# Two-branch cross-attention kernel in raw Bass: hand-placed semaphores over five engines, overlaid SBUF buffers, split float32r matmuls

A Trainium2 kernel in raw Bass, reviewed for correctness before it was run.

## The reference

~~~python
import numpy as np
import jax
import jax.numpy as jnp
def _softmax(x, axis=-1):
    return jax.nn.softmax(x, axis=axis)
def _gelu(x):
    return jax.nn.gelu(x, approximate=True)
def _silu(x):
    return jax.nn.silu(x)
def _sigmoid(x):
    return jax.nn.sigmoid(x)
def _layernorm(x, axis=-1, eps=1e-05):
    m = jnp.mean(x, axis=axis, keepdims=True)
    v = jnp.var(x, axis=axis, keepdims=True)
    return (x - m) / jnp.sqrt(v + eps)
def _scatter_add(tgt, idx, src, axis=0):
    return tgt.at[idx].add(src)
def _segment_sum(src, seg, n):
    return jax.ops.segment_sum(src, seg, n)
kernel_name = 'mk_xattn_seq_d1_seqx_r2_f32fa6'
def setup_inputs(seed: int=0):
    np.random.seed(seed)
    _w = jnp.asarray
    def _rec_inputs():
        import jax
        import jax.numpy as jnp
        _rk = jax.random.key(seed)
        x = -0.0001548 + 1 * jax.random.normal(jax.random.fold_in(_rk, 1), (2, 2048, 640), jnp.float32)
        _lenS = 2048 - jax.random.randint(jax.random.fold_in(_rk, 7), (2,), 0, max(1, 2048 // 4) + 1, jnp.int32)
        _lenS2 = 128 - jax.random.randint(jax.random.fold_in(_rk, 8), (2,), 0, max(1, 128 // 4) + 1, jnp.int32)
        _ctx_768P = jax.random.normal(jax.random.fold_in(_rk, 11), (2, 16, 384), jnp.float32)
        _ctx_768c = jax.random.dirichlet(jax.random.fold_in(_rk, 511), 0.3 * jnp.ones((16,), jnp.float32), (2, 128))
        _ctx_768t = jnp.einsum('bsk,bkd->bsd', _ctx_768c, _ctx_768P)
        _ctx_768t = _ctx_768t * jax.lax.rsqrt(jnp.mean(jnp.square(_ctx_768t)) + 1e-12) * 0.953939
        ctx_768 = 0.00141353 + 0.998943 * (_ctx_768t + 0.3 * jax.random.normal(jax.random.fold_in(_rk, 611), (2, 128, 384), jnp.float32))
        return (x, ctx_768)
    x, ctx_768 = _rec_inputs()
    def _L0_xattn_setup():
        import jax, jax.numpy as jnp
        import numpy as np
        HEADS = 8
        NUM_TOKENS = 4
        CROSS_ATTENTION_DIM = 384
        def _mha(q, k, v, heads=HEADS):
            B, Sq, H = q.shape
            Sk = k.shape[1]
            d = H // heads
            qh = q.reshape(B, Sq, heads, d).transpose(0, 2, 1, 3)
            kh = k.reshape(B, Sk, heads, d).transpose(0, 2, 1, 3)
            vh = v.reshape(B, Sk, heads, d).transpose(0, 2, 1, 3)
            scores = jnp.einsum('bhqd,bhkd->bhqk', qh, kh) * jnp.asarray(d, q.dtype) ** (-0.5)
            probs = jax.nn.softmax(scores, axis=-1)
            out = jnp.einsum('bhqk,bhkd->bhqd', probs, vh)
            return out.transpose(0, 2, 1, 3).reshape(B, Sq, H)
        key = jax.random.key(seed)
        ks = jax.random.split(key, 10)
        B, S, H, CAD, T = (4, 512, 640, CROSS_ATTENTION_DIM, NUM_TOKENS)
        sc = 0.02
        return {'hidden_states': jax.random.normal(ks[0], (B, S, H), jnp.float32), 'encoder_hidden_states': jax.random.normal(ks[1], (B, 77 + T, CAD), jnp.float32), 'Wq': jax.random.normal(ks[2], (H, H), jnp.float32) * sc, 'Wk': jax.random.normal(ks[3], (CAD, H), jnp.float32) * sc, 'Wv': jax.random.normal(ks[4], (CAD, H), jnp.float32) * sc, 'Wq_ca': jax.random.normal(ks[5], (T, H), jnp.float32) * sc, 'Wk_ca': jax.random.normal(ks[6], (CAD, H), jnp.float32) * sc, 'Wv_ca': jax.random.normal(ks[7], (CAD, H), jnp.float32) * sc, 'Wout': jax.random.normal(ks[8], (H, H), jnp.float32) * sc, 'b_out': jnp.zeros((H,), jnp.float32)}
    _L0_xattn_all = _L0_xattn_setup()
    _L0_xattn_in = {k: v for k, v in _L0_xattn_all.items() if k in ('Wq', 'Wk', 'Wv', 'Wq_ca', 'Wk_ca', 'Wv_ca', 'Wout', 'b_out')}
    del _L0_xattn_all
    return {'x': x, 'ctx_768': ctx_768, 'L0_xattn_Wq': _L0_xattn_in['Wq'], 'L0_xattn_Wk': _L0_xattn_in['Wk'], 'L0_xattn_Wv': _L0_xattn_in['Wv'], 'L0_xattn_Wq_ca': _L0_xattn_in['Wq_ca'], 'L0_xattn_Wk_ca': _L0_xattn_in['Wk_ca'], 'L0_xattn_Wv_ca': _L0_xattn_in['Wv_ca'], 'L0_xattn_Wout': _L0_xattn_in['Wout'], 'L0_xattn_b_out': _L0_xattn_in['b_out']}
def reference(x, ctx_768, L0_xattn_Wq, L0_xattn_Wk, L0_xattn_Wv, L0_xattn_Wq_ca, L0_xattn_Wk_ca, L0_xattn_Wv_ca, L0_xattn_Wout, L0_xattn_b_out):
    import jax
    import jax.numpy as jnp
    def _L0_xattn_ref(hidden_states, encoder_hidden_states, Wq, Wk, Wv, Wq_ca, Wk_ca, Wv_ca, Wout, b_out):
        import jax, jax.numpy as jnp
        import numpy as np
        HEADS = 8
        NUM_TOKENS = 4
        CROSS_ATTENTION_DIM = 384
        def _mha(q, k, v, heads=HEADS):
            B, Sq, H = q.shape
            Sk = k.shape[1]
            d = H // heads
            qh = q.reshape(B, Sq, heads, d).transpose(0, 2, 1, 3)
            kh = k.reshape(B, Sk, heads, d).transpose(0, 2, 1, 3)
            vh = v.reshape(B, Sk, heads, d).transpose(0, 2, 1, 3)
            scores = jnp.einsum('bhqd,bhkd->bhqk', qh, kh) * jnp.asarray(d, q.dtype) ** (-0.5)
            probs = jax.nn.softmax(scores, axis=-1)
            out = jnp.einsum('bhqk,bhkd->bhqd', probs, vh)
            return out.transpose(0, 2, 1, 3).reshape(B, Sq, H)
        residual = hidden_states
        unet_size = residual.shape[1]
        end_pos = encoder_hidden_states.shape[1] - NUM_TOKENS
        enc = encoder_hidden_states[:, :end_pos, :]
        ca = encoder_hidden_states[:, end_pos:, :]
        query = hidden_states @ Wq
        keyt = enc @ Wk
        valt = enc @ Wv
        hs = _mha(query, keyt, valt)
        ca_q1 = jnp.einsum('btc,th->bch', ca, Wq_ca)
        indices = np.linspace(0, CROSS_ATTENTION_DIM - 1, unet_size).astype(np.int64)
        ca_q1 = ca_q1[:, indices, :]
        ca_hs1 = _mha(ca_q1, residual, residual)
        ca_q2 = ca_hs1 @ Wq
        ca_k2 = ca @ Wk_ca
        ca_v2 = ca @ Wv_ca
        ca_hs2 = _mha(ca_q2, ca_k2, ca_v2)
        out = hs + ca_hs2
        out = out @ Wout + b_out
        out = out + residual
        return out
    x = _L0_xattn_ref(x, ctx_768, L0_xattn_Wq, L0_xattn_Wk, L0_xattn_Wv, L0_xattn_Wq_ca, L0_xattn_Wk_ca, L0_xattn_Wv_ca, L0_xattn_Wout, L0_xattn_b_out)
    return x
_drawn_inputs = setup_inputs
def setup_inputs(seed=0):
    import zlib
    import numpy as np
    out = dict(_drawn_inputs(seed))
    spreads = {'L0_xattn_b_out': (0.0, 0.1)}
    factors = {'L0_xattn_Wq': 7.813, 'L0_xattn_Wk': 7.767, 'L0_xattn_Wq_ca': 8.0, 'L0_xattn_Wk_ca': 8.0}
    for name, (base, spread) in spreads.items():
        noise = np.random.default_rng([zlib.crc32(name.encode()), seed]).standard_normal(out[name].shape)
        drawn = base * np.exp(spread * noise) if base else spread * noise
        out[name] = jnp.asarray(drawn.astype(out[name].dtype))
    for name, factor in factors.items():
        out[name] = (out[name] * factor).astype(out[name].dtype)
    return out
~~~

## The kernel

A first version; none has passed the check yet.

The kernel computes both attention branches, the output projection, the bias and the residual in one launch, looping over the two batches. It folds `Wq` into the keys and `Wout` into the values. It evaluates the second branch only for its 384 distinct query rows, and expands the result to 2048 rows with a selection matmul. The `scores` and `output` products run as float32r high and low halves with three matmuls each. Semaphores with running targets order the five engines, and short-lived buffers share SBUF.

~~~python
import numpy as np
import concourse.bass as bass
from concourse import mybir
from contextlib import ExitStack
F32, F32R = mybir.dt.float32, mybir.dt.float32r
ALU, ACT, AX = mybir.AluOpType, mybir.ActivationFunctionType, mybir.AxisListType
P = 128
B, S, H = 2, 2048, 640
NH, D = 8, 80
CAD = 384
NT = 4
NK = P - NT
SCALE = float(D) ** -0.5
TILES = S // P
KT = H // P
CT = CAD // P
SETS, R = 2, 4
SW = R * NK
BANK = 512
SLOTS = 32
HALF = H // 2
def gather_pairs():
    index = np.linspace(0, CAD - 1, S).astype(np.int64)
    assert (index == (np.arange(S) * (CAD - 1)) // (S - 1)).all()
    return [(i, c) for i in range(TILES)
            for c in range(index[i * P] // P, index[i * P + P - 1] // P + 1)]
def build(nc, x, ctx_in, wq, wk, wv, wqca, wkca, wvca, wout, bout, out):
    pairs = gather_pairs()
    ctx = ExitStack()
    with ctx:
        def sb(name, shape, dt=F32):
            return ctx.enter_context(nc.sbuf_tensor(name, shape, dt))
        def sem(name):
            return ctx.enter_context(nc.semaphore(name))
        ident = sb("ident", [P, P])
        headmask = sb("headmask", [P, KT, NH])
        wca = sb("wca", [P, KT, NH, NT])
        sel = sb("sel", [P, len(pairs), P])
        kv = sb("kv", [D + 1, NH, 2, P])
        wh = sb("wh", [D + 1, NH, H])
        mm_hi = sb("mm_hi", [P, KT * SETS * BANK], F32R)
        mm_lo = sb("mm_lo", [P, KT * SETS * BANK], F32R)
        wk2 = sb("wk2", [P, KT, NH, NT])
        xin = sb("xin", [P, 2, H])
        xb = sb("xb", [P, 4, R, D + 1])
        negmax = sb("negmax", [P, 2, NH])
        top = sb("top", [P, 2, NH])
        sums = sb("sums", [P, 2, NH])
        rinv = sb("rinv", [P, TILES, NH])
        gs = sb("gs", [P, 2, NH, SLOTS])
        as_ = sb("as_", [P, CT, NH, SLOTS])
        aT = sb("aT", [P, SETS, CAD], F32R)
        gk = sb("gk", [P, 4, P], F32R)
        mraw = sb("mraw", [P, CT, NH])
        rl = sb("rl", [P, CT, NH])
        s2 = sb("s2", [P, CT * NH, NT])
        e2 = sb("e2", [P, CT * NH, NT])
        m2 = sb("m2", [P, CT * NH])
        l2 = sb("l2", [P, CT * NH])
        r2 = sb("r2", [P, CT * NH])
        p2 = sb("p2", [P, CT, NH * NT])
        p2x = sb("p2x", [P, TILES, NH, NT])
        with nc.sbuf_tensor("ex", [P, TILES, NH, NK], F32) as ex:
            pass
        with (nc.sbuf_tensor("wq_in", [P, KT, H], F32) as wq_in, nc.sbuf_tensor("wkv_in", [P, 4, CT, H], F32) as wkv_in,
              nc.sbuf_tensor("ctx_tok", [P, CAD], F32) as ctx_tok, nc.sbuf_tensor("ctxT", [P, CT, P], F32) as ctxT,
              nc.sbuf_tensor("ones_row", [1, P], F32) as ones_row, nc.sbuf_tensor("wqca_in", [NT, H], F32) as wqca_in):
            pass
        reserve_ex = sb("reserve_ex", [P, TILES * NH * NK])
        with nc.sbuf_tensor("hs1", [P, CT, NH, D], F32) as hs1:
            pass
        with nc.sbuf_tensor("e", [P, R, CAD], F32) as e:
            pass
        xT_hi = sb("xT_hi", [P, 2, KT, P], F32R)
        xT_lo = sb("xT_lo", [P, 2, KT, P], F32R)
        with nc.sbuf_tensor("gT", [P, SETS, S], F32R) as gT:
            pass
        with nc.sbuf_tensor("hs1T", [P, CT, KT, P], F32) as hs1T:
            pass
        probs = sb("probs", [P, 2, NH, P])
        pT_hi = sb("pT_hi", [P, 2, NH, P], F32R)
        pT_lo = sb("pT_lo", [P, 2, NH, P], F32R)
        res = sb("res", [P, 2, H])
        PS = ctx.enter_context(nc.psum_tensor("PS", [P, 8, BANK], F32))
        def flat(first, banks=2):
            return PS[:, first:first + banks, :].rearrange("p b n -> p (b n)")
        def scores_of(u):
            return PS[:, 4 + 2 * u:6 + 2 * u, :]
        def g_of(u):
            return scores_of(u)[:, :, SW:SW + R * NT].rearrange("p s (r t) -> p s r t", r=R)
        def mm(half):
            return half[:, :].rearrange("p (k s n) -> p k s n", k=KT, s=SETS)
        def vw(half):
            return half[:, :].rearrange("p (h f n) -> p h f n", h=NH, f=2)
        def nsum_of(h):
            return wh[:, :, :].rearrange("p h n -> p (h n)")[:, h * CAD:(h + 1) * CAD]
        consts_in, sel_made, mask_made, gs_set = sem("consts_in"), sem("sel_made"), sem("mask_made"), sem("gs_set")
        ident0, ident_made = sem("ident0"), sem("ident_made")
        wca_ps, wca_made = sem("wca_ps"), sem("wca_made")
        ctx_in_s, wkv_in_s, wq_in_s, wout_in_s = sem("ctx_loaded"), sem("wkv_loaded"), sem("wq_loaded"), sem("wout_loaded")
        ctxT_ps, ctxT_made, as_hi, as_made = sem("ctxT_ps"), sem("ctxT_made"), sem("as_hi"), sem("as_made")
        wqT_ps, wqT_made = sem("wqT_ps"), sem("wqT_made")
        kv_ps, kv_made = sem("kv_ps"), sem("kv_made")
        mm_ps, mmh_made, mml_made = sem("mm_ps"), sem("mmh_made"), sem("mml_made")
        x_in = [sem("x_in0"), sem("x_in1")]
        xT_ps, xTh_made, xTl_made = sem("xT_ps"), sem("xTh_made"), sem("xTl_made")
        sc_ps, top_made, negmax_made, exp_made = sem("sc_ps"), sem("top_made"), sem("negmax_made"), sem("exp_made")
        gs_hi, gs_made, gT_ps, gT_made = sem("gs_hi"), sem("gs_made"), sem("gT_ps"), sem("gT_made")
        rinv_made = sem("rinv_made")
        vw_ps, vwh_made, vwl_made = sem("vw_ps"), sem("vwh_made"), sem("vwl_made")
        aT_ps, aT_made = sem("aT_ps"), sem("aT_made")
        mx_ps, mx_made, asm_hi, asm_made = sem("mx_ps"), sem("mx_made"), sem("asm_hi"), sem("asm_made")
        xb_in = [sem(f"xb_in{k}") for k in range(4)]
        gk_made, sT_ps, e_made, pv_done, ns_made = sem("gk_made"), sem("sT_ps"), sem("e_made"), sem("pv_done"), sem("ns_made")
        nT_ps, rl_made, hs1_made, hT_ps, hT_made = sem("nT_ps"), sem("rl_made"), sem("hs1_made"), sem("hT_ps"), sem("hT_made")
        s2_ps, m2_made, s2_made, e2_made = sem("s2_ps"), sem("m2_made"), sem("s2_made"), sem("e2_made")
        l2_made, r2_made, p2_made, p2x_ps, p2x_made = sem("l2_made"), sem("r2_made"), sem("p2_made"), sem("p2x_ps"), sem("p2x_made")
        probs_made, pT_ps, pTh_made, pTl_made = sem("probs_made"), sem("pT_ps"), sem("pTh_made"), sem("pTl_made")
        out_ps, res_made = sem("out_ps"), sem("res_made")
        stored = [sem("stored0"), sem("stored1")]
        block = ctx.enter_context(nc.Block())
        x_rows = x.rearrange("b s n -> (b s) n")
        out_rows = out.rearrange("b s n -> (b s) n")
        @block.sync
        def _(sp):
            sp.dma_start(wqca_in[:, :], wqca).then_inc(consts_in, 16)
            sp.wait_ge(mask_made, 3)
            sp.dma_start(kv[D:D + 1, 0, 1, :], ones_row[:, :]).then_inc(consts_in, 16)
            with sp.Fori(0, B) as b:
                sp.wait_ge(probs_made, b * TILES)
                sp.dma_start(ctx_tok[:, :], ctx_in.rearrange("b t n -> (b t) n")[bass.ds(b * P, P), :]).then_inc(ctx_in_s, 16)
                for n, w in enumerate((wk, wkca, wv, wvca)):
                    sp.dma_start(wkv_in[:, n], w.rearrange("(c p) n -> p c n", p=P)).then_inc(wkv_in_s, 16)
                sp.dma_start(wq_in[:, :, :], wq.rearrange("(j p) n -> p j n", p=P)).then_inc(wq_in_s, 16)
                def load_x(i, u):
                    sp.dma_start(xin[:, u, :], x_rows[bass.ds(b * S + i * P, P), :]).then_inc(x_in[u], 16)
                sp.wait_ge(res_made, b * TILES)
                load_x(0, 0)
                load_x(1, 1)
                with sp.Fori(1, TILES // 2) as ni:
                    i = ni * 2
                    for u in range(2):
                        sp.wait_ge(xT_ps, b * TILES + i + (u - 1))
                        load_x(i + u, u)
                sp.wait_ge(mm_ps, (b + 1) * KT * SETS)
                sp.dma_start(wh[0:D, :, :], wout.rearrange("(h d) n -> d h n", d=D)).then_inc(wout_in_s, 16)
                sp.dma_start(wh[D:D + 1, 0, :], bout.rearrange("(a n) -> a n", a=1)).then_inc(wout_in_s, 16)
                for s in range(SETS):
                    def load_xb(kt, k):
                        sp.dma_start(xb[:, k, :, 0:D],
                                     x_rows[bass.ds(b * S + kt * P, P), s * R * D:(s + 1) * R * D]
                                     .rearrange("p (r d) -> p r d", r=R)).then_inc(xb_in[k], 16)
                    for k in range(4):
                        if s:
                            sp.wait_ge(pv_done, b * 128 + 52 + 4 * k)
                        load_xb(k, k)
                    with sp.Fori(1, TILES // 4) as nkt:
                        kt = nkt * 4
                        for k in range(4):
                            sp.wait_ge(pv_done, b * 128 + s * 64 + kt * 4 + (4 * k - 12))
                            load_xb(kt + k, k)
                sp.wait_ge(xT_ps, (b + 1) * TILES)
                load_x(0, 0)
                load_x(1, 1)
                def store(i, u):
                    sp.wait_ge(res_made, b * TILES + i + 1)
                    sp.dma_start(out_rows[bass.ds(b * S + i * P, P), :], res[:, u, :]).then_inc(stored[u], 16)
                with sp.Fori(0, TILES // 2 - 1) as ni:
                    i = ni * 2
                    for u in range(2):
                        store(i + u, u)
                        load_x(i + (u + 2), u)
                for u in range(2):
                    store(TILES - 2 + u, u)
            for u in range(2):
                sp.wait_ge(stored[u], B * TILES // 2 * 16)
        @block.gpsimd
        def _(pool):
            nc.gpsimd.memset(ident[:, :], 0.0).then_inc(ident0, 1)
            nc.gpsimd.memset(headmask[:, :, :], 1.0).then_inc(ident0, 1)
            pool.wait_ge(ident0, 2)
            nc.gpsimd.affine_select(out=ident[:, :], in_=ident[:, :], compare_op=ALU.not_equal, fill=1.0, base=0,
                                    pattern=[[-1, P]], channel_multiplier=1).then_inc(ident_made, 1)
            nc.gpsimd.affine_select(out=headmask[:, :, :], in_=headmask[:, :, :], compare_op=ALU.is_ge, fill=0.0, base=0,
                                    pattern=[[P, KT], [-D, NH]], channel_multiplier=1).then_inc(ident0, 1)
            pool.wait_ge(ident0, 3)
            nc.gpsimd.affine_select(out=headmask[:, :, :], in_=headmask[:, :, :], compare_op=ALU.is_gt, fill=0.0, base=D,
                                    pattern=[[-P, KT], [D, NH]], channel_multiplier=-1).then_inc(mask_made, 1)
            nc.gpsimd.memset(ones_row[:, :], 1.0).then_inc(mask_made, 1)
            pool.wait_ge(mask_made, 2)
            nc.gpsimd.memset(ones_row[:, NK:P], 0.0).then_inc(mask_made, 1)
            nc.gpsimd.memset(sel[:, :, :], 1.0).then_inc(sel_made, 1)
            pool.wait_ge(sel_made, 1)
            for n, (i, c) in enumerate(pairs):
                base = (CAD - 1) * P * i - (S - 1) * P * c
                nc.gpsimd.affine_select(out=sel[:, n, :], in_=sel[:, n, :], compare_op=ALU.is_ge, fill=0.0, base=base,
                                        pattern=[[CAD - 1, P]], channel_multiplier=-(S - 1)).then_inc(sel_made, 1)
            pool.wait_ge(sel_made, 1 + len(pairs))
            for n, (i, c) in enumerate(pairs):
                base = (CAD - 1) * P * i - (S - 1) * P * c
                nc.gpsimd.affine_select(out=sel[:, n, :], in_=sel[:, n, :], compare_op=ALU.is_gt, fill=0.0,
                                        base=(S - 1) - base, pattern=[[-(CAD - 1), P]],
                                        channel_multiplier=S - 1).then_inc(sel_made, 1)
            with pool.Fori(0, B) as b:
                pool.wait_ge(p2x_made, b + 1)
                def normalise(i, u):
                    nc.gpsimd.tensor_tensor(probs[:, u, :, 0:NK], ex[:, bass.ds(i, 1)].rearrange("p a h k -> p (a h) k"),
                                            rinv[:, bass.ds(i, 1), :].rearrange("p a h -> p (a h)").unsqueeze(2)
                                            .broadcast_to([P, NH, NK]), ALU.mult)
                    nc.gpsimd.tensor_copy(probs[:, u, :, NK:P], p2x[:, bass.ds(i, 1)].rearrange("p a h k -> p (a h) k"))\
                        .then_inc(probs_made, 1)
                normalise(0, 0)
                normalise(1, 1)
                with pool.Fori(1, TILES // 2) as ni:
                    i = ni * 2
                    for u in range(2):
                        pool.wait_ge(pT_ps, b * TILES + i + (u - 1))
                        normalise(i + u, u)
        @block.scalar
        def _(act):
            with act.Fori(0, B) as b:
                for h in range(NH):
                    act.wait_ge(wqT_ps, b * NH + h + 1)
                    nc.scalar.activation(wh[0:D, h, :], flat(2 * (h % 2))[0:D, 0:H], ACT.Copy).then_inc(wqT_made, 1)
                for n in range(KT * SETS):
                    act.wait_ge(mm_ps, b * KT * SETS + n + 1)
                    nc.scalar.activation(mm(mm_hi)[:, n // 2, n % 2, 0:SW].rearrange("p (r k) -> p r k", r=R),
                                         PS[:, n % 4, :].rearrange("p (r k) -> p r k", r=R)[:, :, 0:NK],
                                         ACT.Copy).then_inc(mmh_made, 1)
                def xT(i, u, ring=True):
                    act.wait_ge(xT_ps, b * TILES + i + 1)
                    if ring:
                        act.wait_ge(sc_ps, b * TILES + i + (-1))
                    nc.scalar.activation(xT_hi[:, u].rearrange("p k n -> p (k n)"), flat(0)[:, 0:H],
                                         ACT.Copy).then_inc(xTh_made, 1)
                def soft(i, u):
                    act.wait_ge(negmax_made, b * TILES + i + 1)
                    for h in range(NH):
                        last = nc.scalar.activation(
                            ex[:, bass.ds(i, 1), h, :].rearrange("p a k -> p (a k)"),
                            scores_of(u)[:, h // R, (h % R) * NK:(h % R + 1) * NK], ACT.Exp,
                            bias=negmax[:, u, h:h + 1], scale=SCALE, accum_out=sums[:, u, h:h + 1])
                    last.then_inc(exp_made, 1)
                def g(i):
                    act.wait_ge(gT_ps, b * TILES + i + 1)
                    nc.scalar.activation(gT[:, :, bass.ds(i * P, P)], PS[:, 2, 0:SETS * P].rearrange("p (s n) -> p s n", s=SETS),
                                         ACT.Copy).then_inc(gT_made, 1)
                xT(0, 0, False)
                xT(1, 1, False)
                soft(0, 0)
                with act.Fori(0, TILES // 2 - 1) as ni:
                    i = ni * 2 + 1
                    for v in range(2):
                        xT(i + (v + 1), v)
                        soft(i + v, 1 - v)
                        g(i + (v - 1))
                soft(TILES - 1, 1)
                g(TILES - 2)
                g(TILES - 1)
                for n in range(2 * NH):
                    act.wait_ge(vw_ps, b * 2 * NH + n + 1)
                    nc.scalar.activation(vw(mm_hi)[:, n // 2, n % 2, :], PS[:, n % 4, 0:HALF], ACT.Copy).then_inc(vwh_made, 1)
                act.wait_ge(aT_ps, b * 3 + 1)
                nc.scalar.activation(aT[:, 0, :], PS[:, 4, 0:CAD], ACT.Copy).then_inc(aT_made, 1)
                for s in range(SETS):
                    act.wait_ge(aT_ps, b * 3 + 2 + s)
                    nc.scalar.activation(aT[:, s, :], PS[:, s, 0:CAD], ACT.Copy).then_inc(aT_made, 1)
                for s in range(SETS):
                    def key_exps(kt, first=False):
                        for r in range(R):
                            act.wait_ge(sT_ps, b * 128 + s * 64 + kt * 4 + (r + 1))
                            if not first:
                                act.wait_ge(pv_done, b * 128 + s * 64 + kt * 4 + (r - 3))
                            nc.scalar.activation(e[:, r, :], PS[:, 4 + r, 0:CAD], ACT.Exp, scale=SCALE).then_inc(e_made, 1)
                    key_exps(0, s == 0)
                    with act.Fori(1, TILES) as kt:
                        key_exps(kt)
                for c in range(CT):
                    act.wait_ge(hT_ps, b * CT + c + 1)
                    nc.scalar.activation(hs1T[:, c].rearrange("p k n -> p (k n)"), flat((6, 0, 2)[c])[:, 0:H],
                                         ACT.Copy).then_inc(hT_made, 1)
                act.wait_ge(s2_made, b + 1)
                nc.scalar.activation(e2[:, :, :], s2[:, :, :], ACT.Exp, scale=SCALE).then_inc(e2_made, 1)
                def pT(i, u, ring=True):
                    act.wait_ge(pT_ps, b * TILES + i + 1)
                    if ring:
                        act.wait_ge(out_ps, b * TILES + i + (-1))
                    nc.scalar.activation(pT_hi[:, u].rearrange("p h n -> p (h n)"), flat(2 * u), ACT.Copy).then_inc(pTh_made, 1)
                pT(0, 0, False)
                pT(1, 1, False)
                with act.Fori(1, TILES // 2) as ni:
                    i = ni * 2
                    for u in range(2):
                        pT(i + u, u)
        @block.vector
        def _(dve):
            nc.vector.memset(gs[:, :, :, :], 0.0).then_inc(gs_set, 1)
            nc.vector.memset(as_[:, :, :, :], 0.0).then_inc(gs_set, 1)
            nc.vector.memset(xb[:, :, :, :], 1.0).then_inc(gs_set, 1)
            dve.wait_ge(gs_set, 1)
            nc.vector.memset(gs[:, :, :, 16:18], 1.0).then_inc(gs_set, 1)
            dve.wait_ge(wca_ps, 1)
            dve.wait_ge(mask_made, 3)
            for j in range(KT):
                last = nc.vector.tensor_tensor(wca[:, j], PS[:, 0, j * NT:(j + 1) * NT].unsqueeze(1).broadcast_to([P, NH, NT]),
                                               headmask[:, j, :].unsqueeze(2).broadcast_to([P, NH, NT]), ALU.mult)
            last.then_inc(wca_made, 1)
            with dve.Fori(0, B) as b:
                dve.wait_ge(ctxT_ps, b + 1)
                nc.vector.tensor_copy(ctxT[:, :, :].rearrange("p c n -> p (c n)"), PS[:, 0, 0:CAD]).then_inc(ctxT_made, 1)
                dve.wait_ge(ctxT_made, b + 1)
                dve.wait_ge(gs_set, 4)
                def as_half(c, lo):
                    return as_[:, c, :, 0:16].rearrange("p h (a l t) -> p h a l t", a=2, l=2)[:, :, :, lo, :]
                def ca(c):
                    return ctxT[:, c, NK:P].unsqueeze(1).unsqueeze(1).broadcast_to([P, NH, 2, NT])
                for c in range(CT):
                    nc.vector.tensor_copy(as_half(c, 0).bitcast(F32R), ca(c)).then_inc(as_hi, 1)
                dve.wait_ge(as_hi, (b + 1) * CT)
                for c in range(CT):
                    nc.vector.tensor_tensor(as_half(c, 1).bitcast(F32R), ca(c), as_half(c, 0), ALU.subtract).then_inc(as_made, 1)
                for n in range(4):
                    dve.wait_ge(kv_ps, b * 4 + n + 1)
                    nc.vector.tensor_copy(kv[0:D, 2 * n:2 * n + 2].rearrange("p h a n -> p (h a n)"),
                                          PS[0:D, 4 + n, :]).then_inc(kv_made, 1)
                dve.wait_ge(wca_made, 1)
                for n in range(KT * SETS):
                    j, s = n // 2, n % 2
                    ps = PS[:, n % 4, :].rearrange("p (r k) -> p r k", r=R)
                    dve.wait_ge(mmh_made, b * KT * SETS + n + 1)
                    nc.vector.tensor_tensor(mm(mm_lo)[:, j, s, 0:SW].rearrange("p (r k) -> p r k", r=R), ps[:, :, 0:NK],
                                            mm(mm_hi)[:, j, s, 0:SW].bitcast(F32).rearrange("p (r k) -> p r k", r=R), ALU.subtract)
                    nc.vector.tensor_copy(wk2[:, j, s * R:(s + 1) * R, :], ps[:, :, NK:P]).then_inc(mml_made, 1)
                for s in range(SETS):
                    nc.vector.tensor_copy(mm(mm_hi)[:, :, s, SW:BANK], wca[:, :, s * R:(s + 1) * R, :].rearrange("p k r t -> p k (r t)"))\
                        .then_inc(mml_made, 1)
                dve.wait_ge(mml_made, b * 14 + 12)
                for s in range(SETS):
                    nc.vector.tensor_tensor(mm(mm_lo)[:, :, s, SW:BANK], wca[:, :, s * R:(s + 1) * R, :].rearrange("p k r t -> p k (r t)"),
                                            mm(mm_hi)[:, :, s, SW:BANK].bitcast(F32), ALU.subtract).then_inc(mml_made, 1)
                def xT(i, u):
                    dve.wait_ge(xTh_made, b * TILES + i + 1)
                    nc.vector.tensor_tensor(xT_lo[:, u].rearrange("p k n -> p (k n)"), flat(0)[:, 0:H],
                                            xT_hi[:, u].bitcast(F32).rearrange("p k n -> p (k n)"), ALU.subtract).then_inc(xTl_made, 1)
                def gs_half(u, s, lo):
                    return gs[:, u, s * R:(s + 1) * R, 8 * lo:8 * lo + 8].rearrange("p r (a t) -> p r a t", a=2)
                def g_rep(u, s):
                    return g_of(u)[:, s].unsqueeze(2).broadcast_to([P, R, 2, NT])
                def soft(i, u, first=False):
                    dve.wait_ge(sc_ps, b * TILES + i + 1)
                    if not first:
                        dve.wait_ge(exp_made, b * TILES + i + (-1))
                    nc.vector.tensor_reduce(top[:, u, :].rearrange("p (s r) -> p s r", s=SETS), scores_of(u)[:, :, 0:SW].rearrange("p s (r k) -> p s r k", r=R),
                                            AX.X, ALU.max).then_inc(top_made, 1)
                    dve.wait_ge(top_made, b * TILES + i + 1)
                    nc.vector.tensor_scalar(negmax[:, u, :], top[:, u, :], -SCALE, None, ALU.mult).then_inc(negmax_made, 1)
                    if not first:
                        dve.wait_ge(gT_ps, b * TILES + i + (-1))
                    for s in range(SETS):
                        nc.vector.tensor_copy(gs_half(u, s, 0).bitcast(F32R), g_rep(u, s)).then_inc(gs_hi, 1)
                    dve.wait_ge(gs_hi, b * 2 * TILES + i * 2 + 2)
                    for s in range(SETS):
                        last = nc.vector.tensor_tensor(gs_half(u, s, 1).bitcast(F32R), g_rep(u, s), gs_half(u, s, 0), ALU.subtract)
                    last.then_inc(gs_made, 1)
                def inv(i, u):
                    dve.wait_ge(exp_made, b * TILES + i + 1)
                    nc.vector.reciprocal(rinv[:, bass.ds(i, 1), :].rearrange("p a h -> p (a h)"), sums[:, u, :]).then_inc(rinv_made, 1)
                xT(0, 0)
                xT(1, 1)
                soft(0, 0, True)
                inv(0, 0)
                xT(2, 0)
                soft(1, 1, True)
                with dve.Fori(1, TILES // 2 - 1) as ni:
                    i = ni * 2
                    for u in range(2):
                        xT(i + (u + 1), 1 - u)
                        inv(i + (u - 1), 1 - u)
                        soft(i + u, u)
                xT(TILES - 1, 1)
                inv(TILES - 3, 1)
                soft(TILES - 2, 0)
                inv(TILES - 2, 0)
                soft(TILES - 1, 1)
                inv(TILES - 1, 1)
                for n in range(2 * NH):
                    dve.wait_ge(vwh_made, b * 2 * NH + n + 1)
                    nc.vector.tensor_tensor(vw(mm_lo)[:, n // 2, n % 2, :], PS[:, n % 4, 0:HALF],
                                            vw(mm_hi)[:, n // 2, n % 2, :].bitcast(F32), ALU.subtract).then_inc(vwl_made, 1)
                for n in range(CT * NH):
                    c, h = n // NH, n % NH
                    dve.wait_ge(mx_ps, b * CT * NH + n + 1)
                    nc.vector.tensor_reduce(mraw[:, c, h:h + 1], flat(4 * (n % 2), 4), AX.X, ALU.max).then_inc(mx_made, 1)
                dve.wait_ge(mx_made, (b + 1) * CT * NH)
                nc.vector.tensor_scalar(as_[:, :, :, 16].bitcast(F32R), mraw[:, :, :], -1.0, None, ALU.mult).then_inc(asm_hi, 1)
                dve.wait_ge(asm_hi, b + 1)
                nc.vector.scalar_tensor_tensor(as_[:, :, :, 17].bitcast(F32R), mraw[:, :, :], -1.0, as_[:, :, :, 16],
                                               ALU.mult, ALU.subtract).then_inc(asm_made, 1)
                for s in range(SETS):
                    def key_stack(kt, k):
                        nc.vector.tensor_copy(gk[:, k, :], gT[:, s, bass.ds(kt * P, P)].bitcast(F32)).then_inc(gk_made, 1)
                    for k in range(4):
                        if s:
                            dve.wait_ge(sT_ps, b * 128 + 52 + 4 * k)
                        else:
                            dve.wait_ge(gT_made, (b + 1) * TILES)
                        key_stack(k, k)
                    with dve.Fori(1, TILES // 4) as nkt:
                        kt = nkt * 4
                        for k in range(4):
                            dve.wait_ge(sT_ps, b * 128 + s * 64 + kt * 4 + (4 * k - 12))
                            key_stack(kt + k, k)
                    dve.wait_ge(pv_done, b * 128 + (s + 1) * 64)
                    for r in range(R):
                        h = s * R + r
                        nc.vector.tensor_copy(nsum_of(h), PS[0:D + 1, r, 0:CAD]).then_inc(ns_made, 1)
                for c in range(CT):
                    ps = PS[:, 2 * c:2 * c + 2, 0:R * (D + 1)].rearrange("p s (r d) -> p s r d", r=R)
                    dve.wait_ge(nT_ps, b * CT + c + 1)
                    nc.vector.reciprocal(rl[:, c, :].rearrange("p (s r) -> p s r", s=SETS), ps[:, :, :, D]).then_inc(rl_made, 1)
                    dve.wait_ge(rl_made, b * CT + c + 1)
                    for s in range(SETS):
                        last = nc.vector.tensor_tensor(hs1[:, c, s * R:(s + 1) * R, :], ps[:, s, :, 0:D],
                                                       rl[:, c, s * R:(s + 1) * R].unsqueeze(2).broadcast_to([P, R, D]), ALU.mult)
                    last.then_inc(hs1_made, 1)
                dve.wait_ge(s2_ps, b + 1)
                sc2 = PS[:, 4, 0:CT * NH * NT].rearrange("p (g t) -> p g t", t=NT)
                nc.vector.tensor_reduce(m2[:, :], sc2, AX.X, ALU.max).then_inc(m2_made, 1)
                dve.wait_ge(m2_made, b + 1)
                nc.vector.tensor_tensor(s2[:, :, :], sc2, m2[:, :].unsqueeze(2).broadcast_to([P, CT * NH, NT]), ALU.subtract).then_inc(s2_made, 1)
                dve.wait_ge(e2_made, b + 1)
                nc.vector.tensor_reduce(l2[:, :], e2[:, :, :], AX.X, ALU.add).then_inc(l2_made, 1)
                dve.wait_ge(l2_made, b + 1)
                nc.vector.reciprocal(r2[:, :], l2[:, :]).then_inc(r2_made, 1)
                dve.wait_ge(r2_made, b + 1)
                nc.vector.tensor_tensor(p2[:, :, :].rearrange("p c (h t) -> p (c h) t", t=NT), e2[:, :, :],
                                        r2[:, :].unsqueeze(2).broadcast_to([P, CT * NH, NT]), ALU.mult).then_inc(p2_made, 1)
                dve.wait_ge(p2x_ps, b + 1)
                nc.vector.tensor_copy(p2x[:, :, :, :].rearrange("p i h t -> p (i h t)"), PS[:, 5, :]).then_inc(p2x_made, 1)
                def pT(i, u):
                    dve.wait_ge(pTh_made, b * TILES + i + 1)
                    nc.vector.tensor_tensor(pT_lo[:, u].rearrange("p h n -> p (h n)"), flat(2 * u),
                                            pT_hi[:, u].bitcast(F32).rearrange("p h n -> p (h n)"), ALU.subtract).then_inc(pTl_made, 1)
                def add_x(i, u):
                    dve.wait_ge(out_ps, b * TILES + i + 1)
                    dve.wait_ge(x_in[u], b * TILES * 16 + (TILES // 2 + 1) * 16 + (i - u) * 8)
                    dve.wait_ge(stored[u], b * (TILES // 2) * 16 + (i - u) * 8)
                    nc.vector.tensor_tensor(res[:, u, :].rearrange("p (f n) -> p f n", f=2), PS[:, 4 + 2 * u:6 + 2 * u, 0:HALF],
                                            xin[:, u, :].rearrange("p (f n) -> p f n", f=2), ALU.add).then_inc(res_made, 1)
                pT(0, 0)
                with dve.Fori(0, TILES // 2 - 1) as ni:
                    i = ni * 2
                    for u in range(2):
                        pT(i + (u + 1), 1 - u)
                        add_x(i + u, u)
                pT(TILES - 1, 1)
                add_x(TILES - 2, 0)
                add_x(TILES - 1, 1)
        @block.tensor
        def _(pe):
            mul = nc.tensor.matmul
            pe.wait_ge(consts_in, 32)
            pe.wait_ge(ident_made, 1)
            for j in range(KT):
                last = nc.tensor.transpose(PS[:, 0, j * NT:(j + 1) * NT], wqca_in[:, j * P:(j + 1) * P], ident[0:NT, 0:NT])
            last.then_inc(wca_ps, 1)
            pe.wait_ge(mask_made, 3)
            with pe.Fori(0, B) as b:
                pe.wait_ge(wca_made, 1)
                pe.wait_ge(ctx_in_s, b * 16 + 16)
                for c in range(CT):
                    last = nc.tensor.transpose(PS[:, 0, c * P:(c + 1) * P], ctx_tok[:, c * P:(c + 1) * P], ident[:, :])
                last.then_inc(ctxT_ps, 1)
                pe.wait_ge(res_made, b * TILES)
                pe.wait_ge(ctxT_made, b + 1)
                pe.wait_ge(wkv_in_s, (b + 1) * 64)
                for h in range(NH):
                    for a in range(2):
                        at = (h % 2) * 256 + a * P
                        for w, t0, t1 in ((2 * a, 0, NK), (2 * a + 1, NK, P)):
                            for c in range(CT):
                                last = mul(PS[0:D, 4 + h // 2, at + t0:at + t1], wkv_in[:, w, c, h * D:(h + 1) * D],
                                           ctxT[:, c, t0:t1], start=(c == 0), stop=(c == CT - 1))
                    if h % 2:
                        last.then_inc(kv_ps, 1)
                pe.wait_ge(wq_in_s, (b + 1) * 16)
                for h in range(NH):
                    if h >= 2:
                        pe.wait_ge(wqT_made, b * NH + h - 1)
                    for j in range(KT):
                        last = nc.tensor.transpose(flat(2 * (h % 2))[0:D, j * P:(j + 1) * P], wq_in[:, j, h * D:(h + 1) * D], ident[:, :])
                    last.then_inc(wqT_ps, 1)
                pe.wait_ge(kv_made, (b + 1) * 4)
                pe.wait_ge(wqT_made, (b + 1) * NH)
                for n in range(KT * SETS):
                    if n >= 4:
                        pe.wait_ge(mml_made, b * 14 + n - 3)
                    for r in range(R):
                        h = (n % 2) * R + r
                        last = mul(PS[:, n % 4, r * P:(r + 1) * P], wh[0:D, h, (n // 2) * P:(n // 2 + 1) * P], kv[0:D, h, 0, :],
                                   start=True, stop=True)
                    last.then_inc(mm_ps, 1)
                def xT(i, u, first=False):
                    pe.wait_ge(x_in[u], b * TILES * 16 + (i - u) * 8 + 16)
                    if not first:
                        pe.wait_ge(xTl_made, b * TILES + i)
                    for j in range(KT):
                        last = nc.tensor.transpose(flat(0)[:, j * P:(j + 1) * P], xin[:, u, j * P:(j + 1) * P], ident[:, :])
                    last.then_inc(xT_ps, 1)
                def scores(i, u, first=False):
                    pe.wait_ge(xTl_made, b * TILES + i + 1)
                    if not first:
                        pe.wait_ge(exp_made, b * TILES + i + (-1))
                        pe.wait_ge(gs_made, b * TILES + i + (-1))
                    for j in range(KT):
                        for n, (l, rr) in enumerate(((xT_hi, mm_hi), (xT_hi, mm_lo), (xT_lo, mm_hi))):
                            for s in range(SETS):
                                last = mul(scores_of(u)[:, s, :], l[:, u, j, :], mm(rr)[:, j, s, :],
                                           start=(j == 0 and n == 0), stop=(j == KT - 1 and n == 2))
                    last.then_inc(sc_ps, 1)
                def g(i, u, first=False):
                    pe.wait_ge(gs_made, b * TILES + i + 1)
                    if not first:
                        pe.wait_ge(gT_made, b * TILES + i)
                    for s in range(SETS):
                        last = nc.tensor.transpose(PS[:, 2, s * P:(s + 1) * P],
                                                   gs[:, u, s * R:(s + 1) * R, :].rearrange("p r n -> p (r n)"), ident[:, :])
                    last.then_inc(gT_ps, 1)
                pe.wait_ge(mml_made, (b + 1) * 14)
                xT(0, 0, True)
                xT(1, 1)
                scores(0, 0, True)
                xT(2, 0)
                scores(1, 1, True)
                g(0, 0, True)
                with pe.Fori(1, TILES // 2 - 1) as ni:
                    i = ni * 2
                    for u in range(2):
                        xT(i + (u + 1), 1 - u)
                        scores(i + u, u)
                        g(i + (u - 1), 1 - u)
                xT(TILES - 1, 1)
                scores(TILES - 2, 0)
                g(TILES - 3, 1)
                scores(TILES - 1, 1)
                g(TILES - 2, 0)
                g(TILES - 1, 1)
                pe.wait_ge(wout_in_s, (b + 1) * 32)
                pe.wait_ge(gT_made, (b + 1) * TILES)
                for n in range(2 * NH):
                    h, f = n // 2, n % 2
                    if n >= 4:
                        pe.wait_ge(vwl_made, b * 2 * NH + n - 3)
                    rows = D + 1 if h == 0 else D
                    mul(PS[:, n % 4, 0:HALF], kv[0:rows, h, 1, :], wh[0:rows, h, f * HALF:(f + 1) * HALF],
                        start=True, stop=True).then_inc(vw_ps, 1)
                pe.wait_ge(as_made, (b + 1) * CT)
                pe.wait_ge(exp_made, (b + 1) * TILES)
                pe.wait_ge(gs_made, (b + 1) * TILES)
                for c in range(CT):
                    last = nc.tensor.transpose(PS[:, 4, c * P:(c + 1) * P], as_[:, c, 0:R, :].rearrange("p r n -> p (r n)"), ident[:, :])
                last.then_inc(aT_ps, 1)
                pe.wait_ge(aT_made, b * 3 + 1)
                pe.wait_ge(vwl_made, (b + 1) * 2 * NH)
                for n in range(CT * NH):
                    c, h = n // NH, n % NH
                    r = h % R
                    if n >= 2:
                        pe.wait_ge(mx_made, b * CT * NH + n - 1)
                    for q in range(4):
                        last = mul(PS[:, 4 * (n % 2) + q, :], aT[r * SLOTS:r * SLOTS + 16, 0, c * P:(c + 1) * P],
                                   gT[r * SLOTS:r * SLOTS + 16, h // R, q * BANK:(q + 1) * BANK], start=True, stop=True)
                    last.then_inc(mx_ps, 1)
                pe.wait_ge(asm_made, b + 1)
                for s in range(SETS):
                    for c in range(CT):
                        last = nc.tensor.transpose(PS[:, s, c * P:(c + 1) * P],
                                                   as_[:, c, s * R:(s + 1) * R, :].rearrange("p r n -> p (r n)"), ident[:, :])
                    last.then_inc(aT_ps, 1)
                pe.wait_ge(aT_made, b * 3 + 3)
                for s in range(SETS):
                    base = s * 64
                    def sT(kt, k, r):
                        if r == 0:
                            pe.wait_ge(gk_made, b * 2 * TILES + s * TILES + kt + 1)
                        mul(PS[:, 4 + r, 0:CAD], gk[r * SLOTS:r * SLOTS + 18, k, :], aT[r * SLOTS:r * SLOTS + 18, s, :],
                            start=True, stop=True).then_inc(sT_ps, 1)
                    def pv(kt, k, r, start, stop, n):
                        pe.wait_ge(e_made, b * 128 + base + kt * 4 + (r + 1))
                        if r == 0:
                            pe.wait_ge(xb_in[k], b * 128 + s * 64 + (kt - k) * 4 + 16)
                        mul(PS[0:D + 1, r, 0:CAD], xb[:, k, r, :], e[:, r, :], start=start, stop=stop).then_inc(pv_done, 1)
                    for r in range(R):
                        sT(0, 0, r)
                    if s:
                        pe.wait_ge(ns_made, b * NH + R)
                    for kt in range(4):
                        for r in range(R):
                            pv(kt, kt, r, kt == 0, False, 0)
                            sT(kt + 1, (kt + 1) % 4, r)
                    with pe.Fori(1, TILES // 4 - 1) as nkt:
                        kt = nkt * 4
                        for k in range(4):
                            for r in range(R):
                                pv(kt + k, k, r, False, False, 0)
                                sT(kt + (k + 1), (k + 1) % 4, r)
                    for k in range(4):
                        for r in range(R):
                            pv(TILES - 4 + k, k, r, False, k == 3, 0)
                            if k < 3:
                                sT(TILES - 3 + k, k + 1, r)
                pe.wait_ge(ns_made, (b + 1) * NH)
                for c in range(CT):
                    for h in range(NH):
                        at = (h % R) * (D + 1)
                        last = nc.tensor.transpose(PS[:, 2 * c + h // R, at:at + D + 1], nsum_of(h)[:, c * P:(c + 1) * P],
                                                   ident[0:D + 1, 0:D + 1])
                    last.then_inc(nT_ps, 1)
                for c in range(CT):
                    pe.wait_ge(hs1_made, b * CT + c + 1)
                    for j in range(KT):
                        last = nc.tensor.transpose(flat((6, 0, 2)[c])[:, j * P:(j + 1) * P],
                                                   hs1[:, c].rearrange("p h d -> p (h d)")[:, j * P:(j + 1) * P], ident[:, :])
                    last.then_inc(hT_ps, 1)
                for c in range(CT):
                    pe.wait_ge(hT_made, b * CT + c + 1)
                    for j in range(KT):
                        last = mul(PS[:, 4, c * 32:(c + 1) * 32], hs1T[:, c, j, :], wk2[:, j].rearrange("p h t -> p (h t)"),
                                   start=(j == 0), stop=(j == KT - 1))
                last.then_inc(s2_ps, 1)
                pe.wait_ge(sel_made, 1 + 2 * len(pairs))
                pe.wait_ge(p2_made, b + 1)
                for n, (i, c) in enumerate(pairs):
                    last = mul(PS[:, 5, i * 32:(i + 1) * 32], sel[:, n, :], p2[:, c, :],
                               start=(n == 0 or pairs[n - 1][0] != i), stop=(n + 1 == len(pairs) or pairs[n + 1][0] != i))
                last.then_inc(p2x_ps, 1)
                def pT(i, u, first=False):
                    pe.wait_ge(probs_made, b * TILES + i + 1)
                    if not first:
                        pe.wait_ge(pTl_made, b * TILES + i + (-1))
                    for h in range(NH):
                        last = nc.tensor.transpose(flat(2 * u)[:, h * P:(h + 1) * P], probs[:, u, h, :], ident[:, :])
                    last.then_inc(pT_ps, 1)
                def output(i, u, first=False):
                    pe.wait_ge(pTl_made, b * TILES + i + 1)
                    if not first:
                        pe.wait_ge(res_made, b * TILES + i + (-1))
                    for h in range(NH):
                        for n, (l, rr) in enumerate(((pT_hi, mm_hi), (pT_hi, mm_lo), (pT_lo, mm_hi))):
                            for f in range(2):
                                last = mul(PS[:, 4 + 2 * u + f, 0:HALF], l[:, u, h, :], vw(rr)[:, h, f, :],
                                           start=(h == 0 and n == 0), stop=(h == NH - 1 and n == 2))
                    last.then_inc(out_ps, 1)
                pT(0, 0, True)
                pe.wait_ge(p2x_made, b + 1)
                pT(1, 1, True)
                output(0, 0, True)
                pT(2, 0)
                output(1, 1, True)
                with pe.Fori(1, TILES // 2 - 1) as ni:
                    i = ni * 2
                    for u in range(2):
                        pT(i + (u + 1), 1 - u)
                        output(i + u, u)
                pT(TILES - 1, 1)
                output(TILES - 2, 0)
                output(TILES - 1, 1)
_INS = ['x', 'ctx_768', 'L0_xattn_Wq', 'L0_xattn_Wk', 'L0_xattn_Wv', 'L0_xattn_Wq_ca', 'L0_xattn_Wk_ca', 'L0_xattn_Wv_ca',
        'L0_xattn_Wout', 'L0_xattn_b_out']
def kernel(**inputs):
    import concourse.bacc as bacc
    from concourse.bass_utils import run_bass_kernel_spmd as run
    nc = bacc.Bacc("TRN2", target_bir_lowering=False, num_devices=1)
    arrays, args = {}, []
    for name in _INS:
        a = np.ascontiguousarray(inputs[name])
        arrays[f"in_{name}"] = a
        args.append(nc.dram_tensor(f"in_{name}", a.shape, mybir.dt.from_np(a.dtype), kind="ExternalInput").ap())
    args.append(nc.dram_tensor("out_0", (B, S, H), F32, kind="ExternalOutput").ap())
    build(nc, *args)
    r = run(nc, [arrays], core_ids=[0])
    return r.results[0]["out_0"]
~~~

## The check

The check is the build for the chip, then a run in the instruction-level simulator with its race detector on. The run must end, and the outputs must be finite and agree with the reference within bounds. The ways it can end:

A. it passes
B. a data race: two accesses to the same memory (SBUF, PSUM or DRAM) that nothing orders, a PSUM bank conflict among them
C. a semaphore race: a wait that different increments can meet, or an increment or clear that is not ordered with a wait and can change what the wait sees
D. deadlock or hang: instructions wait on each other for ever, whether the build finds the cycle, the simulator stops, or the run times out
E. NaN or inf turns up in an output or on the way
F. wrong values: finite, but they differ from the reference by more than the check allows
G. a read of memory that was never written or still holds another tile's data, or an access out of bounds
H. the build refuses the kernel: no space, an operand or instruction that the hardware rules do not allow, or a check of the builder such as low-precision accumulation
I. the chip stops the program with an error

## The review, before the run

**PSUM bank sharing: the least trusted place.** In DVE `soft`, `negmax_made` fires before the `gs_half` copies. ACT then runs eight `Exp` reads of `scores_of(u)` while DVE reads `g_of(u)`, columns 496..511 of the same two banks. Nothing orders the two readers. No data is at stake: both only read, and PE rewrites the banks only after `exp_made` and `gs_made` reach i-1. The Trainium skill's PSUM page says two engines reading one bank × quadrant still collide on silicon. A detector that pairs accesses only when one is a write stays quiet; one that counts any same-bank pair reports it.

**Other banks.**
- xT (0,1), g (2) and scores (4–7) are disjoint. `xT` waits `xTl_made` ≥ i, and DVE follows ACT through `xTh_made`.
- mm and vw rotate four banks; `n - 3` means reader n-4 is done.
- In the key phase, pv uses banks 0–3 and sT uses 4–7. `sT(kt+1, r)` follows `pv(kt, r)`, which waited for `e_made`.
- nT uses 0–5, and hT uses (6, 0, 2) after the matching `hs1_made`. s2 in bank 4 follows `hs1_made` 3. p2x in bank 5 is read before `output(0)`.

**Overlaid SBUF.**
- `ex` takes 63,488 bytes; the load buffers over it take 49,664. Batch 1 reloads wait `probs_made` ≥ 16.
- `hs1` (7,680) and `e` (6,144) lie in xT_hi/xT_lo (10,240). PE passes through both uses in order.
- `gT` is 16,384 bytes, exactly probs + pT_hi. `hs1T` lies inside probs and is read before `p2x_made`, which the pool awaits.
- `nsum_of` reuses `wh` after vw, and the bias row is reloaded each batch.
- The total is about 209,150 bytes per partition, under the roughly 208 KiB (212,992) usable.

**Counts.**
- `mml_made`: 10 + 2 + 2 = 14 per batch.
- `x_in[u]`: 8 + 8 loads = 256 per batch. `add_x` waits 144 + 16m, the second phase's load m.
- `xb_in[k]`: 64 per set. Reuse waits `pv_done` ≥ 52 + 4k across sets, which is (13+k)·4.
- `stored[u]`: 128 per batch, final wait 256.
- `sel_made`: 18 pairs, 1 + 36 = 37.
- `aT_made`: 3 per batch.
- DMAs sharing a semaphore (`wkv_in_s`, `wout_in_s`, `consts_in`) are awaited only at their full sum.

**Deadlock.** ACT runs xT(i+1), soft(i), g(i-1). PE runs xT(i+1), scores(i), g(i-1). DVE runs xT(i+1), inv(i-1), soft(i). Prologues and tails cover tiles 0..15 once each. The output loops match in the same way. SP issues `wout` before any xb wait. DVE restacks `gk` for set 1 only after `pv_done` 64, which PE reaches without it.

**Same-engine hazards.** `top_made`, `gs_hi`, `as_hi`, `asm_hi`, `rl_made`, `m2_made`, `l2_made`, `r2_made` and the self-wait on `mml_made` each cover a read-after-write. `sums[u]` is rewritten only after negmax(i), which DVE issues after inv(i-1).

**Initialisation.** `xb` column D, gs slots 16–31 and `as_` are memset. DVE waits `gs_set` 4 before producing `kv_made`, which precedes the first xb DMA through `mm_ps`.

**Accumulation.** Groups sharing a bank run one after another, so a later `start` clears only finished groups' bits. The scores and output groups that interleave lie in different banks.

**Operands.** No DVE instruction takes two PSUM tensors. Patterns have at most three free dimensions. Matmul operands share base partitions 0/32/64/96, which the skill's TensorE page allows. Every float32r matmul operand is written as float32r. Using handles after their `with` closes relies on the builder keeping addresses.

**Numerics and layout.** Slots [hi,hi,lo,lo] against [hi,lo,hi,lo] give all four products. The maximum is subtracted as hi + lo. `ones_row` is zero past 124, so the bias enters once. `headmask` and `sel` inequalities match head bounds and `(383 s)//2047`.

Only the shared-bank reads and builder details stay open.

A 59%, B 20%, C 3%, D 2%, E 1%, F 5%, G 1%, H 8%, I 1%.
Forecast: A.

## The result

The version failed with a data race.

~~~text
PsumBankConflict: PSUM bank conflict (core 0): Activation READ(PS) and the earlier DVE READ(PS) both use PSUM bank 4, partitions 0-31, and nothing orders them: the earlier instruction is DVE instruction #49 and engine Activation is only synchronized with DVE instructions through #48. Two engines may not access one 2048-byte PSUM bank within the same 32-partition quadrant at the same time, reads included and whether or not their bytes overlap (here partitions 0-127 on DVE and 0-127 on Activation): the bank is one single-ported RAM per partition and the hardware does not arbitrate. On trn2 the NEFF runs to completion and NRT reports TRAINIUM_NC_ERROR_TYPE_PSUM_COLLISION (NRT_EXEC_COMPLETED_WITH_ERR, code 1004), a colliding read can return corrupted data and a colliding Activation or DVE write is mostly dropped; measured for every pairing of a PE write, an Activation read or write and a DVE read or write in one block, clean across quadrants and across banks. Order the two with a semaphore wait, or put them on different banks. (neuron-cc's scheduler fences such pairs, in a pass concourse does not run; Tile serializes the accesses to each PSUM bank.)
Prior Instruction I-1205 : DVE TensorCopy out=[dt.float32r@gs_set:[[512, 128], [32, 4], [1, 8]]] in=[dt.float32@PS_set+2544:[[4096, 128], [4, 4], [0, 2], [1, 4]]]  update:S[gs_hi]++1
Current Instruction I-632 : ACT Activation wait:S[negmax_made]>=R[Activation_tmp_623] out=[dt.float32@ex_set:[[15872, 128], [1, 124]], dt.float32@sums_set:[[16, 128], [1, 1]]] in=[dt.float32@PS_set+2048:[[4096, 128], [1, 124]], dt.float32@negmax_set:[[16, 128], [1, 1]], 0.11180339887498948, 0] func=ActivationFunctionType.Exp 
~~~

## The repair

A later version passed the same check. Against the failing version:

~~~diff
--- before.py
+++ after.py
@@ -352,8 +352,6 @@
                         dve.wait_ge(exp_made, b * TILES + i + (-1))
                     nc.vector.tensor_reduce(top[:, u, :].rearrange("p (s r) -> p s r", s=SETS), scores_of(u)[:, :, 0:SW].rearrange("p s (r k) -> p s r k", r=R),
                                             AX.X, ALU.max).then_inc(top_made, 1)
-                    dve.wait_ge(top_made, b * TILES + i + 1)
-                    nc.vector.tensor_scalar(negmax[:, u, :], top[:, u, :], -SCALE, None, ALU.mult).then_inc(negmax_made, 1)
                     if not first:
                         dve.wait_ge(gT_ps, b * TILES + i + (-1))
                     for s in range(SETS):
@@ -362,6 +360,9 @@
                     for s in range(SETS):
                         last = nc.vector.tensor_tensor(gs_half(u, s, 1).bitcast(F32R), g_rep(u, s), gs_half(u, s, 0), ALU.subtract)
                     last.then_inc(gs_made, 1)
+                    dve.wait_ge(top_made, b * TILES + i + 1)
+                    dve.wait_ge(gs_made, b * TILES + i + 1)
+                    nc.vector.tensor_scalar(negmax[:, u, :], top[:, u, :], -SCALE, None, ALU.mult).then_inc(negmax_made, 1)
                 def inv(i, u):
                     dve.wait_ge(exp_made, b * TILES + i + 1)
                     nc.vector.reciprocal(rinv[:, bass.ds(i, 1), :].rearrange("p a h -> p (a h)"), sums[:, u, :]).then_inc(rinv_made, 1)
~~~

## Which parts matter

Each of these was run through the same check:

- only the part of the repair at lines 355 to 356 (from `dve.wait_ge(top_made, b * TILES + i + 1)`) of the failing version: deadlocked ("DeadlockException: Deadlock detected! / simulate(): machine quiescent with 33 timeline(s) still parked — deadlock: /   core 0 I-1215: parked on SemWait { wait: SyncWait { sync_type: semaphore, id: 131, ant_name: Some("exp_made"), wait_mode: sem_ge_reg, wait_value: None, wait_reg: Some("DVE_tmp_1193") }, receive_overhead_ns: 7 }")
- only the part of the repair at lines 365 to 365 (from `def inv(i, u):`) of the failing version: failed with a data race, as before

## Why

**The fault.** In DVE `soft`, the signal that releases ACT comes too early. The failing order is:

1. `nc.vector.tensor_reduce(top[:, u, :]...` reads the scores.
2. `nc.vector.tensor_scalar(negmax[:, u, :], top[:, u, :], -SCALE, None, ALU.mult).then_inc(negmax_made, 1)` runs.
3. Two `nc.vector.tensor_copy(gs_half(u, s, 0).bitcast(F32R), g_rep(u, s))` read `g_of(u)`.
4. Two subtracts read `g_of(u)` again, and the last raises `gs_made`.

ACT `soft` has one wait before its eight `Exp` instructions, `act.wait_ge(negmax_made, b * TILES + i + 1)`. Step 2 meets it, so steps 3 and 4 are unordered against every `Exp` of the tile.

The two engines read different columns of the same banks. `SW = R * NK` is 4 × 124 = 496. Per bank, `scores_of(u)` holds scores in columns 0..495 and `g_of(u)` in 496..511. For u = 0 the banks are 4 and 5.

**Reading the message.** The DVE input starts at PS+2544 = 4 × 512 + 496: bank 4, the s = 0 copy. The ACT input starts at PS+2048 = 4 × 512: bank 4, head 0.

Counting DVE instructions without waits gives 4 memsets, 5 for `wca`, 1 for `ctxT`, 6 for `as_` and 4 for `kv`. The `mm_lo`/`wk2` loop adds 20, the `wca` columns of `mm_hi` and `mm_lo` add 4, and `xT(0, 0)` and `xT(1, 1)` add 2. That makes 46.

In `soft(0, 0, True)` the reduce is #47, `negmax` is #48 and the s = 0 copy is #49. "synchronized with DVE instructions through #48" is therefore exactly the `negmax_made` increment, in the first batch at tile 0. Every later tile runs the same sequence on banks 4–5 or 6–7; the run stopped at the first pair.

**The repair.** It moves the `top_made` wait and the `tensor_scalar` below the subtracts and adds `dve.wait_ge(gs_made, b * TILES + i + 1)`. `negmax_made` now follows all of DVE's PSUM reads of the tile, so ACT starts only when DVE has left both banks. This is a real ordering, not a silenced check.

It brings no new cycle. The `gT_ps` wait now stands before `negmax`, and it needs `g(i-2)`. PE issues `g(i-2)` before `scores(i)`, whose `sc_ps` DVE has already awaited.

**The parts.** Both are needed, because together they are one move.

- Lines 355 to 356 alone delete the only producer of `negmax_made`. ACT parks at the wait in its first `soft(0, 0)`, before any `Exp`. DVE skips the `exp_made` wait in `soft(0, 0, True)`, so its first one in code order is in `inv(0, 0)`. It parks there, waiting for ACT. This matches the printed wait on `exp_made` with a DVE register.
- Line 365 alone adds the late signal but keeps the early one. ACT is still released by step 2, and the race remains.

**Not settled.** The added `gs_made` wait was not tested apart from the move. The message credits ACT with DVE instructions "through #48", which suggests that a later increment also covers earlier DVE instructions, so the move with only the `top_made` wait might pass (not run). Putting the g columns in a bank of their own was not run either. What the later start of the `Exp` instructions costs in time is not shown.

## On a chip

Yes, where the accesses overlap in time: the Trainium skill's PSUM page reports that a ScalarE read and a VectorE read on one bank × quadrant raise `PSUM_COLLISION` (status 1004) even on disjoint columns, and that colliding readers mostly get wrong data. The softmax numerators in `ex` or the values in `gs` could then be corrupted. How often the two streams overlap in this kernel was not run on a chip.

## The review in hindsight

The review found the fault and chose another letter. It wrote "Nothing orders the two readers", gave the right columns (496..511) and banks, and called this the least trusted place. It then gave B 20% and forecast A.

The step that went wrong is "No data is at stake: both only read". The review then described two detectors, one that "stays quiet" and one that "reports it", which is right as far as it goes, but its forecast leaned to the first although letter B of the check names a PSUM bank conflict. The PSUM page it cited in the sentence after "No data is at stake" says that read against read is included and that colliding reads mostly return wrong data, so data was at stake. A pair of engines on one bank × quadrant with no order is a bank conflict whatever the direction of the accesses.

Nothing more was needed from the code: `negmax_made` fires on the `tensor_scalar`, the `g_rep(u, s)` reads follow it, and ACT's `soft` has no other wait before its `Exp` instructions. That points to B, whose wording includes a PSUM bank conflict.

The deadlock, count and buffer sections are not contradicted by any run shown.

## What to carry to other kernels

On trn2, order any two engines that touch one PSUM bank in the same 32-partition quadrant, even when both only read and their columns are disjoint. For each signal that lets another engine into a bank, list the producer's instructions after the signal that still touch that bank before the producer next waits, directly or through a third engine, for that engine's accesses to the bank; if there are any, order them with a semaphore wait, for example by making the signal fire after the last of them has completed, or put them on different banks, and check that a later signal closes no cycle of waits. When a signal is moved, remove the early one and add the late one together: here either half alone failed, one by deadlock and one by a data race, as before.
